# A change to a kernel

A Trainium2 kernel in raw Bass for eight cores. Each change is traced through the code before it is run; then its result is given, and at the end why.

## The inputs

From the reference program:

~~~python
kernel_name = 'mk_macaron_d1_jaxref_2048_7c9bac'
def setup_inputs(seed: int = 0):
    np.random.seed(seed)
    _w = jnp.asarray
    def _L0_attn_setup():
        import jax, jax.numpy as jnp
        import numpy as np
        import math
        EMBED_DIM = 2048
        NUM_HEADS = 32
        GROUPS = 4
        HEAD_DIM = EMBED_DIM // NUM_HEADS
        HPG = NUM_HEADS // GROUPS
        key = jax.random.key(seed)
        k_x, k_wq, k_bq, k_wkv, k_bkv = jax.random.split(key, 5)
        B, L = (4, 4096)
        scale = 1.0 / math.sqrt(EMBED_DIM)
        return {'x': jax.random.normal(k_x, (B, L, EMBED_DIM), dtype=jnp.float32), 'Wq': jax.random.normal(k_wq, (EMBED_DIM, EMBED_DIM), dtype=jnp.float32) * scale, 'bq': jax.random.normal(k_bq, (EMBED_DIM,), dtype=jnp.float32) * 0.01, 'Wkv': jax.random.normal(k_wkv, (EMBED_DIM, 2 * HEAD_DIM * GROUPS), dtype=jnp.float32) * scale, 'bkv': jax.random.normal(k_bkv, (2 * HEAD_DIM * GROUPS,), dtype=jnp.float32) * 0.01}
    _L0_attn_in = _L0_attn_setup()
    def _L0_ffn_setup():
        import jax, jax.numpy as jnp
        import numpy as np
        ZERO_POINT = 128.0
        def _dequant(wq, scale):
            return (wq.astype(jnp.float32) - ZERO_POINT) * scale[:, None]
        key = jax.random.key(seed)
        ks = jax.random.split(key, 7)
        H, I = (2048, 8192)
        B, S = (2, 2048)
        hidden_state = jax.random.normal(ks[0], (B, S, H), dtype=jnp.float32)
        gate_w = jax.random.randint(ks[1], (I, H), 0, 256, dtype=jnp.int32)
        up_w = jax.random.randint(ks[2], (I, H), 0, 256, dtype=jnp.int32)
        down_w = jax.random.randint(ks[3], (H, I), 0, 256, dtype=jnp.int32)
        gate_scale = jax.random.uniform(ks[4], (I,), dtype=jnp.float32) * 0.02
        up_scale = jax.random.uniform(ks[5], (I,), dtype=jnp.float32) * 0.02
        down_scale = jax.random.uniform(ks[6], (H,), dtype=jnp.float32) * 0.02
        return {'hidden_state': hidden_state, 'gate_w': gate_w, 'gate_scale': gate_scale, 'up_w': up_w, 'up_scale': up_scale, 'down_w': down_w, 'down_scale': down_scale}
    _L0_ffn_in = _L0_ffn_setup()
    _d = {
        "L0_attn_x": _L0_attn_in["x"],
        "L0_attn_Wq": _L0_attn_in["Wq"],
        "L0_attn_bq": _L0_attn_in["bq"],
        "L0_attn_Wkv": _L0_attn_in["Wkv"],
        "L0_attn_bkv": _L0_attn_in["bkv"],
        "L0_ffn_gate_w": _L0_ffn_in["gate_w"],
        "L0_ffn_gate_scale": _L0_ffn_in["gate_scale"],
        "L0_ffn_up_w": _L0_ffn_in["up_w"],
        "L0_ffn_up_scale": _L0_ffn_in["up_scale"],
        "L0_ffn_down_w": _L0_ffn_in["down_w"],
        "L0_ffn_down_scale": _L0_ffn_in["down_scale"],
    }
    _x0 = _d["L0_attn_x"]
    _d["L0_attn_x"] = jax.random.normal(jax.random.fold_in(jax.random.key(seed), 1), (1, 16384, 2048), dtype=_x0.dtype)
    del _x0
    return _d
~~~

## The kernel

This version passes the check below. Parts that the changes do not touch are left out, as marked.

~~~python
import contextlib
import numpy as np
import concourse.bass as bass
import concourse.mybir as mybir
from concourse.bass_utils import run_bass_kernel_spmd
F32 = mybir.dt.float32
BF16 = mybir.dt.bfloat16
F16 = mybir.dt.float16
I32 = mybir.dt.int32
AF = mybir.ActivationFunctionType
ALU = mybir.AluOpType
N_CORES = 8
T, D, I, G, HD = 2048, 2048, 8192, 4, 64
TT = 1024
HT = TT // 2
KB = D // 128
NCK = 4
IB = I // 128 // NCK
NP = IB // 2
SLAB = 16 * 128
CST = 3 * NP
NS = NCK * CST
SETW = 7 * 1024
NR = 4
GH = D // HD
EPS = 1e-5
GU_PROD = ((0, 0, 0, True), (1, 5, 4, True), (2, 4, 3, True), (0, 1, 1, False),
           (3, 2, 5, True), (2, 6, 2, False), (3, 3, 6, False))
DN_PROD = ((1, 5, 0, True), (0, 4, 1, True), (2, 6, 4, True), (1, 3, 3, False),
# ... lines 30 to 36 stand in the diff
    [("kv", g) for g in range(4)] + [("q", b) for b in range(10)] + [("ln", 0), ("ln", 1)]
    + [("q", b) for b in range(10, 16)],
)
ATT_FROM = (0, 2, 4, 5, 7, 8, 10, 12, 13, 15, 16)
A_ATT = {4 + i: range(ATT_FROM[i], ATT_FROM[i + 1]) for i in range(10)}
A_P1 = ({p: range(4 * p, 4 * p + 4) for p in range(8)},
        {p: range(2 * r.start, 2 * r.stop) for p, r in A_ATT.items()})
A_P2 = ({p: range(4 * p - 52, 4 * p - 48) for p in range(13, 21)},
        {16: range(0, 4), 17: range(4, 8), 18: range(8, 12), 19: range(12, 16), 20: range(16, 24), 21: range(24, 32)})
C_GS, C_US, C_DS, C_BQ, C_BKV, C_IND = 0, 64, 128, 144, 160, 164
C_N = C_IND + 16 * GH
C_ONE, C_DS2 = C_N, C_N + 128
CON_N = C_DS2 + 16
def set_number(f, c, w):
    return f * NS + c * CST + w
def from_ints(s):
    return s < NS
def kept(s):
    return s < NS
INT_ORDER = {s: n for n, s in enumerate(s for s in range(2 * NS) if from_ints(s))}
LOADS, INT_LOADS, STORES = {}, {}, {}
for _s in range(4 * NS):
# ... lines 59 to 61 left out
    STORES[_s] = 16 * sum(kept(z) for z in _same)
def sums_done(s):
    c, w = divmod(s, CST)
    if w < 2 * NP:
        return 64 * c + 3 * (w + 1), 32 * c + w + 1
    return 64 * c + 48 + 2 * (w - 2 * NP + 1), 32 * c + 16 + 2 * (w - 2 * NP + 1)
# ... lines 68 to 72 left out
def for_ffn(n):
    return n in (0, 1, 4, 5)
def unit(n, half, u):
    if half == 0 and in_ffn(n):
        return u % 16, u // 16
    if half == 1 and for_ffn(n):
# ... lines 79 to 94 left out
def host_prep(x, Wq, bq, Wkv, bkv, gw, gs, uw, us, dw, ds):
    x = np.asarray(x, dtype=np.float32).reshape(N_CORES, 2, TT, KB, 128)
    xt = np.ascontiguousarray(x.transpose(0, 1, 3, 4, 2))
    wint = np.empty((NCK, CST, 128, 2, 16, 128), dtype=np.int32)
    for m, W in enumerate((gw, uw)):
        s = slab_layout(np.asarray(W)).reshape(NCK, 2, NP, 128, 16, 128)
        wint[:, m:2 * NP:2] = s.transpose(0, 2, 3, 1, 4, 5)
    s = slab_layout(np.asarray(dw)).reshape(2, NP, 128, NCK, 16, 128)
    wint[:, 2 * NP:] = s.transpose(3, 1, 2, 0, 4, 5)
# ... lines 104 to 116 left out
    shared = dict(wint=wint.reshape(NS, 128, 2 * SLAB),
# ... lines 118 to 120 left out
def build_program():
    nc = bass.Bass("TRN2", target_bir_lowering=False)
    d_x = nc.dram_tensor("x", [2, KB, 128, TT], F32, kind="ExternalInput").ap()
    d_wint = nc.dram_tensor("wint", [NS, 128, 2 * SLAB], I32, kind="ExternalInput").ap()
    d_watt = nc.dram_tensor("watt", [20, 128, SLAB], F32, kind="ExternalInput").ap()
    d_con = nc.dram_tensor("con", [128, C_N], F32, kind="ExternalInput").ap()
    d_xo = nc.dram_tensor("xo", [2, KB, 128, TT], F32, kind="ExternalOutput").ap()
    d_wb = nc.dram_tensor("wb", [NS, 128, 2 * SLAB], BF16, kind="Internal").ap()
    d_y = nc.dram_tensor("y", [4, 128, 8 * HT], BF16, kind="Internal").ap()
    d_at = nc.dram_tensor("at", [2, GH, TT], F32, kind="Internal").ap()
    with contextlib.ExitStack() as stack:
        e = stack.enter_context
        Z = e(nc.sbuf_tensor("Z", [128, 112 * HT], BF16))
        WS = e(nc.sbuf_tensor("WS", [128, 3 * SETW], BF16))
        STG = e(nc.sbuf_tensor("STG", [128, 3 * 1024], F32))
        SG = e(nc.sbuf_tensor("SG", [128, 7 * HT], F32))
        RES = e(nc.sbuf_tensor("RES", [128, NR * TT], F32))
        MR = e(nc.sbuf_tensor("MR", [128, 2 * TT], F32))
        CON = e(nc.sbuf_tensor("CON", [128, CON_N], F32))
        PS = e(nc.psum_tensor("PS", [128, 4096], F32))
        zb, ws, stg, sg, res, mr, con, ps = (X[:] for X in (Z, WS, STG, SG, RES, MR, CON, PS))
        zh = Z[:].bitcast(F16)
        zf = Z[:].bitcast(F32)
        wh = WS[:].bitcast(F16)
        stg_b = STG[:].bitcast(BF16)
        stg_h = STG[:].bitcast(F16)
# ... lines 147 to 153 stand in the diff
                     "lx0 lx1 lx2 lx3 yst0 yst1 yst2 yst3 yld ls1 lsq ls2 lps lmn lms lst lve lsd lrs lxc lny yct "
                     "akv adk apr psc as8 ad0 aex arc aat ats abl0 abl1 amu aou").split():
            sem[name] = e(nc.semaphore(name))
        def yc(q, k):
            o = (q * 8 + k) * HT
            return zh[:, o:o + HT]
        def ya(n, k, t):
            o = (0 if n == 2 else 56 * HT) + k * TT + t * HT
            return zb[:, o:o + HT]
        def hc(q, j):
            o = 56 * HT + (j * 7 + q) * HT
            return zb[:, o:o + HT]
        def kk_ap(g):
            o = 48 * 256 + g * TT if g < 2 else 88 * 256 + (g - 2) * TT
            return zf[:, o:o + TT]
        def vv_ap(a, g):
            o = (32 if a == 0 else 96) * 256 + g * TT
            return zf[:, o:o + TT]
        def x0_ap(k, t):
            if k < 14:
                o = 56 * 256 + k * TT + t * HT
                return zf[:, o:o + HT]
            o = (k - 14) * TT + t * HT
            return res[:, o:o + HT]
        def sg_ap(i):
            return sg[:, i * HT:(i + 1) * HT]
        s1, g11, up_u, up_v, ga_u, ga_v, ga_c = (sg_ap(i) for i in range(7))
        att = sg[:, 4 * HT:6 * HT]
        def sq_ap(n, i):
            return stg[:, 2 * TT + i * HT:2 * TT + (i + 1) * HT]
        def x_ap(n, half, u):
            if n == 0:
                return x0_ap(*unit(n, half, u))
            if (n, half) == (4, 0):
                return res_ap(128 + u // 2, u % 2, u % 2 + 1)
# ... lines 189 to 194 stand in the diff
        def y_mem(n, u):
            k, t = unit(n, 1, u)
            if for_ffn(n):
                return d_y[((0, 3), (1, 2))[k // 8][t]][:, (k % 8) * HT:(k % 8 + 1) * HT]
            o = (k % 4) * TT + t * HT
            return d_y[k // 4][:, o:o + HT]
        def mean(t):
            return mr[:, t * HT:(t + 1) * HT]
        def rstd(t):
            return mr[:, TT + t * HT:TT + (t + 1) * HT]
        def wq_ap(s, i, view):
            o = (s % 3) * SETW + i * 1024
            return view[:, o:o + 1024]
        def view_of(s):
            return wh if s % CST < 2 * NP else ws
        def raw_ap(s):
            o = (s % 3) * SETW
            return ws[:, o:o + 2 * SLAB]
# ... lines 213 to 217 left out
        def pair(p):
            return ps[:, p * TT:(p + 1) * TT]
        def out_q(f, c, p, which):
            return (0, 64, 160, 224)[f] + 16 * c + 2 * p + which
        def res_ap(q, t0, t1):
            o = (q % NR) * TT
            return res[:, o + t0 * HT:o + t1 * HT]
        def gac_done(q):
            return 16 * (q // NR + 1)
        def gac_wait_all(E, count):
            for r in range(NR):
                E.wait_ge(sem[f"gac{r}"], 16 * ((count - r + NR - 1) // NR))
        with nc.Block() as block:
            @block.sync
            def _(sync):
                def x_load(n, half, u):
                    k, t = unit(n, half, u)
                    r = x_ring(n)
                    if u >= r:
                        if half == 0:
                            sync.wait_ge(sem["ls1"], 32 * n + u - r + 1)
                            sync.wait_ge(sem["lsq"], 32 * n + u - r + 1)
                        else:
                            sync.wait_ge(sem["lny"], 32 * n + u - r + 1)
                    elif half == 0:
                        sync.wait_ge(sem["lny"], 32 * n)
                    else:
                        sync.wait_ge(sem["ls1"], 32 * n + 32)
                        sync.wait_ge(sem["lsq"], 32 * n + 32)
                    if half == 0 and u == 0:
                        if n == 2:
                            gac_wait_all(sync, 64)
                        if n == 3:
                            gac_wait_all(sync, 128)
                            sync.wait_ge(sem["hup"], 4 * 64)
                        if n == 5:
                            gac_wait_all(sync, 160)
                            sync.wait_ge(sem["aou"], 32)
                    if n == 4 and u == 0:
                        gac_wait_all(sync, 144)
                    src = d_x if n == 1 else d_xo
                    sync.dma_start(out=x_ap(n, half, u), in_=src[LN_TILE[n], k][:, t * HT:(t + 1) * HT]).then_inc(
                        sem[f"lx{u % r}"], 16)
                def y_store(n, u):
                    sync.wait_ge(sem["lny"], 32 * n + u + 1)
                    mem = y_mem(n, u)
                    src = stg_b[:, 4 * TT + (u % 4) * HT:4 * TT + (u % 4 + 1) * HT]
                    sync.dma_start(out=mem, in_=src).then_inc(sem[f"yst{u % 4}"], 16)
                def y_loads(n, f):
                    for r in range(4):
                        sync.wait_ge(sem[f"yst{r}"], 128 * (Y_ORDER[n] + 1))
                    sync.wait_ge(sem["pmd"], 7 * set_number(f, 3, 2 * NP))
                    for q in range(4):
                        o = ((0, 1, 2, 5)[q] if for_ffn(n) else q) * 8 * HT
                        sync.dma_start(out=zb[:, o:o + 8 * HT], in_=d_y[q]).then_inc(sem["yld"], 16)
                def xa_load(b):
                    q = 128 + b
                    sync.wait_ge(sem[f"gac{q % NR}"], gac_done(q - NR))
                    if b >= NR:
# ... lines 277 to 285 stand in the diff
                    else:
                        sync.wait_ge(sem["pmd"], 7 * (s - 2))
                    if s < 3 * NS:
                        k = s % NS if kept(s % NS) else NS + s % NS
                        sync.wait_ge(sem[f"wst{k % 3}"], STORES[k])
                    sync.dma_start(out=raw_ap(s), in_=d_wb[s % NS]).then_inc(sem[f"wld{s % 3}"], 16)
                def weights(s):
# ... lines 293 to 300 stand in the diff
                        sync.dma_start(out=d_at[a], in_=ab[0:GH, TT:2 * TT]).then_inc(sem["ats"], 16)
                        sync.wait_ge(sem["ats"], 16 * (a + 1))
                    if b >= 2:
                        sync.wait_ge(sem["aou"], 16 * a + b - 1)
                    o = (b % 2) * TT
                    for h in range(2):
                        row = d_at[a, 2 * b + h:2 * b + h + 1].broadcast_to([64, TT])
                        sync.dma_start(out=ab[64 * h:64 * h + 64, o:o + TT], in_=row).then_inc(
                            sem[f"abl{b % 2}"], 16)
                sync.dma_start(out=con[:, 0:C_N], in_=d_con).then_inc(sem["cld"], 16)
# ... lines 311 to 317 stand in the diff
                        for p in range(22):
                            for u in A_P1[0].get(p, ()):
                                x_load(3, 0, u)
                            for u in A_P2[0].get(p, ()):
                                x_load(3, 1, u)
                        for b in range(NR):
                            xa_load(b)
                        spread(0, 0)
                        spread(0, 1)
                        for b in range(2, 16):
                            spread(0, b)
                            if b + 2 < 16:
                                xa_load(b + 2)
                        for u in range(16):
                            x_load(4, 1, u)
                        load(2 * NS)
                        for u in range(16, 20):
                            x_load(4, 1, u)
                        load(2 * NS + 1)
                        for u in range(20, 32):
                            x_load(4, 1, u)
# ... lines 339 to 357 stand in the diff
                                if w == 17:
                                    y_loads(n, f)
                gac_wait_all(sync, 288)
            @block.tensor
            def _(tensor):
                def products(s, base, table, moving, before):
                    view = view_of(s)
                    for i, (b, wq, mv, opens) in enumerate(table):
                        w = wq_ap(s, wq, view)
                        for k in range(8):
                            before(i, k)
                            mm = tensor.matmul(bank(base + b), w[:, k * 128:(k + 1) * 128], moving(mv, k),
# ... lines 370 to 372 left out
                def gate_up(f, c, j, m):
# ... lines 374 to 376 left out
                    n = F_PHASE[f]
                    first = c == 0 and j == 0 and m == 0
                    def banks_free():
# ... lines 380 to 387 left out
                        elif P > 0:
                            d = P - 2 + m
                            tensor.wait_ge(sem["dne"], 6 * (d + 1))
                            tensor.wait_ge(sem["dna"], 4 * d + 2)
# ... lines 392 to 395 left out
                    def before(i, k):
                        if i == 0:
# ... lines 398 to 402 left out
                            if first and n not in Y_ORDER:
                                tensor.wait_ge(sem["lny"], 32 * n + 4 * k + 1)
# ... lines 405 to 418 left out
                def down(f, c, p):
                    s = set_number(f, c, 2 * NP + p)
                    d = 32 * f + 8 * c + p
                    last = 32 * f + 8 * c + 7
                    def before(i, k):
                        if k == 0 and i == 0:
                            tensor.wait_ge(sem["wcs"], sums_done(s)[0])
                            if p >= 2:
                                tensor.wait_ge(sem["dne"], 6 * (d - 1))
                                tensor.wait_ge(sem["dna"], 4 * (d - 2) + 2)
# ... lines 429 to 454 left out
                def feed_forward(f):
                    for c in range(NCK):
                        for j in range(NP):
                            gate_up(f, c, j, 0)
                            gate_up(f, c, j, 1)
                        for p in range(NP):
                            down(f, c, p)
                        if f < 3 and c in (1, 2):
                            d = 32 * f + 8 * c + 7
                            tensor.wait_ge(sem["dne"], 6 * d + 4)
                            tensor.wait_ge(sem["dna"], 4 * d + 2)
                            ln_half(F_PHASE[f] + 1, c - 1, 4)
# ... lines 467 to 473 left out
                def score(a, b):
# ... lines 475 to 477 left out
                    o = (b % 2) * TT
# ... lines 479 to 484 left out
                def attention(a):
# ... lines 486 to 488 left out
                    else:
                        tensor.wait_ge(sem["lny"], 32 * (n + 1))
                    if a == 0:
                        tensor.wait_ge(sem["dne"], 6 * 64)
                        tensor.wait_ge(sem["dna"], 4 * 64)
# ... lines 494 to 514 left out
                tensor.wait_ge(sem["cld"], 16)
                tensor.wait_ge(sem["cds"], 2)
                ln_half(0, 0, 4)
                ln_half(0, 1, 6)
                feed_forward(0)
                feed_forward(1)
                attention(0)
                attention(1)
                feed_forward(2)
                feed_forward(3)
            @block.scalar
            def _(scalar):
                def convert(s, quarters):
                    for r in quarters:
                        scalar.wait_ge(sem[f"wli{s % 3}"], INT_LOADS[s])
                        scalar.activation(out=wq_ap(s, r, view_of(s)), in_=wq_ap(s, r, view_of(s)),
                                          func=AF.Copy, bias=-128.0).then_inc(sem["cvt"], 1)
# ... lines 532 to 540 stand in the diff
                        scalar.wait_ge(sem[f"x0{k // 2}"], 32)
                    elif n == 4:
                        scalar.wait_ge(sem["aou"], k + 1)
                    else:
                        scalar.wait_ge(sem[f"lx{u % x_ring(n)}"], X_LOADS[n, 0, u])
                    if u == 0 and n in (2, 3, 5):
                        for r in range(4):
                            scalar.wait_ge(sem[f"yst{r}"], 128 * (1 if n == 2 else 2))
                    if k == 0:
                        if n > 0:
                            scalar.wait_ge(sem["lny"], 32 * n)
                        dst = rstd(t)
                    else:
                        if u >= 2:
                            scalar.wait_ge(sem["ls2"], 32 * n + u - 1)
                        dst = sq_ap(n, u % 2)
                    scalar.activation(out=dst, in_=x_ap(n, 0, u), func=AF.Square).then_inc(sem["lsq"], 1)
# ... lines 558 to 563 left out
                def gate(f, c, j):
# ... lines 565 to 568 left out
                    if stats:
                        mean_of(F_PHASE[f] + 1, c - 2, 4)
                    if j > 0:
                        scalar.wait_ge(sem["hup"], 4 * (P - 1) + 3)
                    elif f == 2 and c == 0:
                        scalar.wait_ge(sem["psc"], 32)
                    elif P > 0:
                        scalar.wait_ge(sem["dne"], 6 * (P - 1) + 1)
                    scalar.wait_ge(sem["pmd"], 7 * s + 1)
                    scalar.activation(out=s1, in_=bank(0), func=AF.Copy).then_inc(sem["s1c"], 1)
                    convert_rest(s)
                    if stats:
                        deviation(F_PHASE[f] + 1, c - 2)
                    scalar.wait_ge(sem["pmd"], 7 * s + 4)
                    if P > 0:
                        scalar.wait_ge(sem["hup"], 4 * (P - 1) + 1)
# ... lines 585 to 590 stand in the diff
                    scalar.activation(out=ga_c, in_=ga_c, func=AF.Silu, scale=lo).then_inc(sem["gsl"], 1)
                    scalar.wait_ge(sem["ued"], 5 * g + 5)
                    scalar.activation(out=ga_u, in_=ga_u, func=AF.Silu, scale=hi).then_inc(sem["gsl"], 1)
                    convert_first(s)
                def up(f, c, j):
                    s = set_number(f, c, 2 * j + 1)
                    g = 2 * (32 * f + 8 * c + j) + 1
                    scalar.wait_ge(sem["ued"], 5 * (g - 1) + 1)
# ... lines 599 to 604 stand in the diff
                    d = 32 * f + 8 * c + p
                    b0 = 4 * (p % 2)
                    if p == 0:
                        scalar.wait_ge(sem["hup"], 4 * d + 32)
                    else:
                        scalar.wait_ge(sem["dne"], 6 * (d - 1) + 1)
# ... lines 611 to 619 stand in the diff
                    scalar.wait_ge(sem["dne"], 6 * d + 3)
                    scalar.activation(out=res_ap(q1, 0, 1), in_=bank(b0 + 1), func=AF.Copy, scale=hi).then_inc(
                        sem["dna"], 1)
                    scalar.wait_ge(sem["dne"], 6 * d + 4)
                    scalar.activation(out=res_ap(q0, 1, 2), in_=bank(b0), func=AF.Copy, scale=lo).then_inc(
                        sem["dna"], 1)
                    scalar.wait_ge(sem["dne"], 6 * d + 5)
                    scalar.activation(out=res_ap(q1, 1, 2), in_=res_ap(q1, 1, 2), func=AF.Copy, scale=hi).then_inc(
                        sem["dna"], 1)
                    scalar.wait_ge(sem["dne"], 6 * d + 6)
                    scalar.activation(out=res_ap(q0, 0, 1), in_=res_ap(q0, 0, 1), func=AF.Copy, scale=lo).then_inc(
                        sem["dna"], 1)
                    convert_first(s)
                def scores(a):
# ... lines 634 to 636 left out
                    else:
                        scalar.wait_ge(sem["lny"], 32 * 3)
                    scalar.activation(out=ab[0:GH, 0:TT], in_=ps[0:GH, 3072:4096], func=AF.Copy,
                                      scale=1.0 / 8.0).then_inc(sem["as8"], 1)
                def exponential(a):
                    scalar.wait_ge(sem["ad0"], a + 1)
                    scalar.activation(out=ab[0:GH, 0:TT], in_=ab[0:GH, TT:2 * TT], func=AF.Exp).then_inc(
                        sem["aex"], 1)
                scalar.wait_ge(sem["cld"], 16)
                scalar.activation(out=con[:, C_DS2:C_DS2 + 16], in_=con[:, C_DS:C_DS + 16], func=AF.Copy,
                                  scale=0.5).then_inc(sem["cds"], 1)
                for u in range(32):
                    square(0, u)
                    if u % 4 == 3 and u >= 15:
                        convert(0, ((2, 3, 0, 1, None)[(u - 15) // 4],) if u < 31 else ())
                mean_of(0, 0, 4)
# ... lines 653 to 658 stand in the diff
                        for a in range(2):
                            for pos, (what, m) in enumerate(A_POS[a]):
                                if a == 1 and pos == 1:
                                    exponential(0)
                                if what == "kv":
                                    scalar.wait_ge(sem["wfa"], 20 * a + m + 1)
                                    if a == 1:
                                        scalar.wait_ge(sem["apr"], 16)
                                    for p0, dst in ((0, kk_ap(m)), (64, vv_ap(a, m))):
                                        scalar.activation(
                                            out=dst[p0:p0 + 64], in_=pair(pos % 3)[p0:p0 + 64],
                                            func=AF.Identity,
# ... lines 671 to 677 left out
                                for u in A_P1[a].get(pos, ()):
                                    square(3 + a, u)
# ... lines 680 to 683 left out
                    for c in range(NCK):
                        for j in range(NP):
# ... lines 686 to 689 left out
                        for p in range(NP):
                            down(f, c, p)
            @block.vector
            def _(vector):
                def sums(n, u):
                    k, t = unit(n, 0, u)
                    x = x_ap(n, 0, u)
                    if n == 0:
                        vector.wait_ge(sem[f"x0{k // 2}"], 32)
                    elif n == 4:
                        vector.wait_ge(sem["aou"], k + 1)
                    else:
                        vector.wait_ge(sem[f"lx{u % x_ring(n)}"], X_LOADS[n, 0, u])
                    if k == 0:
                        if n > 0:
                            vector.wait_ge(sem["lxc"], 32 * n)
                        vector.tensor_copy(mean(t), x).then_inc(sem["ls1"], 1)
                        vector.wait_ge(sem["lsq"], 32 * n + u + 1)
                        vector.sem_inc(sem["ls2"], 1)
                        return
                    vector.wait_ge(sem["ls1"], 32 * n + u)
                    vector.tensor_add(mean(t), mean(t), x).then_inc(sem["ls1"], 1)
                    vector.wait_ge(sem["lsq"], 32 * n + u + 1)
                    vector.wait_ge(sem["ls2"], 32 * n + u)
                    vector.tensor_add(rstd(t), rstd(t), sq_ap(n, u % 2)).then_inc(sem["ls2"], 1)
# ... lines 715 to 736 left out
                def scale(n, u):
# ... lines 738 to 743 left out
                    elif for_ffn(n):
# ... lines 745 to 747 left out
                    vector.tensor_mul(dst, x_ap(n, 1, u), rstd(t)).then_inc(sem["lny"], 1)
                def normalise(n, units):
                    for u in units:
# ... lines 751 to 755 left out
                        if for_ffn(n) and n not in Y_ORDER and u % 4 == 3:
                            vector.wait_ge(sem["lny"], 32 * n + u + 1)
# ... lines 758 to 766 left out
                def arrived(s, quarters):
                    if from_ints(s):
                        vector.wait_ge(sem["cvt"], 4 * INT_ORDER[s] + quarters)
                    else:
                        vector.wait_ge(sem[f"wld{s % 3}"], LOADS[s])
                def sums_apart(s, step):
                    v = view_of(s)
                    before = sums_done(s)[0]
                    if s % CST < 2 * NP:
# ... lines 776 to 794 left out
                def sums_in_place(s):
                    v = view_of(s)
                    if kept(s):
                        vector.wait_ge(sem[f"wst{s % 3}"], STORES[s])
                    if s % CST < 2 * NP:
# ... lines 800 to 803 left out
                def next_sums(s, step):
                    if s + 1 < 4 * NS and s + 1 != 2 * NS:
# ... lines 806 to 860 left out
                def slot_free(q):
                    if q >= NR:
                        vector.wait_ge(sem[f"gac{q % NR}"], gac_done(q - NR))
                def down(f, c, p, between):
                    s = set_number(f, c, 2 * NP + p)
                    d = 32 * f + 8 * c + p
                    a, b, cc, dd = (bank(4 * (p % 2) + i) for i in range(4))
                    q1, q0 = out_q(f, c, p, 0), out_q(f, c, p, 1)
                    A, B = res_ap(q1, 1, 2), res_ap(q0, 0, 1)
# ... lines 870 to 876 left out
                    slot_free(q0)
                    vector.tensor_sub(B, cc, A).then_inc(sem["dne"], 1)
                    for step in range(3):
                        next_sums(s, step)
                    between()
                    vector.wait_ge(sem["pmd"], 7 * s + 4)
                    vector.wait_ge(sem["dne"], 6 * d + 2)
                    vector.tensor_add(B, b, B).then_inc(sem["dne"], 1)
                    vector.wait_ge(sem["pmd"], 7 * s + 5)
                    vector.tensor_sub(A, a, A).then_inc(sem["dne"], 1)
                    vector.wait_ge(sem["pmd"], 7 * s + 6)
                    vector.wait_ge(sem["dne"], 6 * d + 4)
# ... lines 889 to 894 stand in the diff
                        vector.wait_ge(sem["adk"], 128 * (a + 1))
                    vector.wait_ge(sem["wfa"], 20 * a + 5 + b)
                    if 16 * a + b >= 2:
                        vector.wait_ge(sem["psc"], 16 * a + b - 1)
                    vector.scalar_tensor_tensor(
                        out=sg[:, o:o + TT], in0=pair(p), scalar=con[:, C_BQ + b:C_BQ + b + 1],
                        in1=kk_ap(b // 4), op0=ALU.add, op1=ALU.mult).then_inc(sem["apr"], 1)
                def softmax(a):
                    vector.wait_ge(sem["as8"], a + 1)
                    vector.tensor_sub(ab[0:GH, TT:2 * TT], ab[0:GH, 0:TT], ab[0:GH, 0:TT]).then_inc(
                        sem["ad0"], 1)
                    vector.wait_ge(sem["aex"], a + 1)
                    vector.reciprocal(ab[0:GH, TT:2 * TT], ab[0:GH, 0:TT]).then_inc(sem["arc"], 1)
                    vector.wait_ge(sem["arc"], a + 1)
                    vector.tensor_mul(ab[0:GH, TT:2 * TT], ab[0:GH, TT:2 * TT], ab[0:GH, 0:TT]).then_inc(
                        sem["aat"], 1)
                def attend(a, b):
# ... lines 912 to 915 left out
                    if a == 1:
                        vector.tensor_mul(res_ap(q, 0, 2), ab[:, (b % 2) * TT:(b % 2 + 1) * TT],
                                          vv_ap(a, b // 4)).then_inc(sem["aou"], 1)
                        return
                    vector.tensor_mul(att, ab[:, (b % 2) * TT:(b % 2 + 1) * TT], vv_ap(a, b // 4)).then_inc(
                        sem["amu"], 1)
                    vector.wait_ge(sem["amu"], b + 1)
                    vector.wait_ge(sem[f"xa{b % NR}"], 16 * (b // NR + 1))
                    vector.tensor_add(res_ap(q, 0, 2), res_ap(q, 0, 2), att).then_inc(sem["aou"], 1)
                vector.memset(ones, 1.0).then_inc(sem["cds"], 1)
                for u in range(32):
                    sums(0, u)
# ... lines 928 to 934 left out
                for f in range(4):
                    n = F_PHASE[f] + 1
                    if f == 2:
                        for a in range(2):
                            if a == 0:
                                vector.wait_ge(sem["pmd"], 7 * 2 * NS)
                            for pos, (what, m) in enumerate(A_POS[a]):
                                if what == "q":
                                    score_product(a, m, pos % 3)
                                if a == 1:
                                    if pos == 1:
                                        softmax(0)
                                    for b in A_ATT.get(pos, ()):
                                        attend(0, b)
                                        sums(4, 2 * b)
                                        sums(4, 2 * b + 1)
                                else:
                                    for u in A_P1[0].get(pos, ()):
                                        sums(3, u)
# ... lines 954 to 959 left out
                        for step in range(3):
                            sums_apart(2 * NS, step)
                    for c in range(NCK):
                        for j in range(NP):
                            if j == 0 and (f, c) not in ((0, 0), (2, 0)):
                                vector.wait_ge(sem["pmd"], 7 * set_number(f, c, 0))
                            if j == 0 and f == 2 and c == 0:
                                vector.wait_ge(sem["wfa"], 40)
                            stats = j == 0 and f < 3 and c in (2, 3)
                            if stats:
                                variance(n, c - 2, 4)
                            gate_up(f, c, j, 0)
                            if stats:
                                inverse(n, c - 2)
# ... lines 974 to 982 stand in the diff
                                if j == 0:
                                    softmax(1)
                                elif j < 5:
                                    attend(1, 4 * j - 2)
# ... lines 987 to 1002 stand in the diff
                    if s >= 3:
                        gpsimd.wait_ge(sem["pmd"], 7 * (s - 2))
                    o = (s % 3) * SETW
                    gpsimd.dma_start(out=view_of(s)[:, o:o + 2 * SLAB], in_=d_wint[s % NS]).then_inc(
                        sem[f"wli{s % 3}"], 16)
                def accumulate(q, tile, d):
                    gpsimd.dma_start(out=d_xo[tile, d], in_=res_ap(q, 0, 2),
                                     accum_op=ALU.add).then_inc(sem[f"gac{q % NR}"], 16)
                def outputs(f, c, p):
# ... lines 1012 to 1021 stand in the diff
                    else:
                        gpsimd.wait_ge(sem["wfa"], z - 8 if z < 36 else z - 2)
                    gpsimd.dma_start(out=wa_ap(z), in_=d_watt[z % 20]).then_inc(sem[f"wla{a_ring(z)}"], 16)
                int_load(0)
                int_load(1)
                for f in range(4):
                    if f == 2:
                        z = 0
                        for a in range(2):
                            for pos, (what, m) in enumerate(A_POS[a]):
                                if what != "ln":
                                    if 9 <= z + 7 < 36:
# ... lines 1034 to 1037 left out
                                if a == 1:
                                    for b in A_ATT.get(pos, ()):
                                        gpsimd.wait_ge(sem["aou"], b + 1)
                                        gpsimd.dma_start(out=d_xo[0, b], in_=res_ap(128 + b, 0, 2)).then_inc(
                                            sem[f"gac{b % NR}"], 16)
                    for c in range(NCK):
                        for w in range(CST):
                            s = set_number(f, c, w)
                            if s + 2 < 2 * NS and from_ints(s + 2):
                                int_load(s + 2)
                            if f == 2 and c == 0 and 2 <= w < 10:
                                for b in (2 * w - 4, 2 * w - 3):
                                    gpsimd.wait_ge(sem["aou"], 16 + b + 1)
                                    accumulate(144 + b, 1, b)
                            if w == 0 and c > 0:
                                outputs(f, c - 1, NP - 1)
                            if w > 2 * NP:
                                outputs(f, c, w - 2 * NP - 1)
# ... lines 1056 to 1058 left out
                    outputs(f, 3, NP - 1)
# ... lines 1060 to 1074 left out
~~~

## The check

Each version is built for the chip and then run in the instruction-level simulator with its race detector on. The run must end, and the outputs must be finite and agree with the reference within bounds. A version can fail by a data race, a semaphore race, a deadlock, NaN or inf, wrong values, a read of memory that it has not written, or a refusal by the build. The simulator fills memory that was never written with NaN and refuses most reads of bytes that still belong to an earlier tile.

## Change 1, to the kernel above

~~~diff
--- before.py
+++ after.py
@@ -30,7 +30,7 @@
            (0, 0, 2, False), (2, 2, 5, False), (3, 1, 6, True))
 LN_TILE = (0, 1, 0, 1, 0, 1)
 F_PHASE = (0, 1, 4, 5)
-P1_AT = (0, 3, 6, 8, 10, 12, 14, 15, 16)
+P1_SET = 4
 A_POS = (
     [("kv", g) for g in range(4)] + [("q", b) for b in range(6)] + [("ln", 0), ("ln", 1)]
     + [("q", b) for b in range(6, 16)],
@@ -147,7 +147,7 @@
         ones = con[:, C_ONE:C_ONE + 128]
         ab = stg[:, 0:2 * TT]
         sem = {}
-        for name in ("cld cds x00 x01 x02 x03 x04 x05 x06 x07 xcp xa0 xa1 xa2 xa3 "
+        for name in ("cld cds x00 x01 x02 x03 x04 x05 x06 x07 xi0 xi1 xad xa0 xa1 xa2 xa3 "
                      "wli0 wli1 wli2 cvt wst0 wst1 wst2 wld0 wld1 wld2 "
                      "wla0 wla1 wla2 wla3 wla4 wla5 wla6 wla7 wla8 wcs wc3 pmd wfa "
                      "s1c ued gsl hup hcb dne dna gac0 gac1 gac2 gac3 "
@@ -189,6 +189,8 @@
             if n in (3, 4):
                 return sg_ap(4 + u % 3)
             return stg[:, (u % 4) * HT:(u % 4 + 1) * HT]
+        def xi_ap(e):
+            return stg[:, (e % 2) * TT:(e % 2 + 1) * TT]
         def y_ap(n, u):
             o = 4 * TT + (u % 4) * HT
             return (stg_h if for_ffn(n) else stg_b)[:, o:o + HT]
@@ -277,9 +279,6 @@
                         sync.wait_ge(sem["ls1"], 32 * 4 + 2 * (b - NR) + 2)
                         sync.wait_ge(sem["lsq"], 32 * 4 + 2 * (b - NR) + 2)
                     sync.dma_start(out=res_ap(q, 0, 2), in_=d_xo[0, b]).then_inc(sem[f"xa{b % NR}"], 16)
-                def keep(s):
-                    sync.wait_ge(sem["cvt"], 4 * INT_ORDER[s] + 4)
-                    sync.dma_start(out=d_wb[s % NS], in_=raw_ap(s)).then_inc(sem[f"wst{s % 3}"], 16)
                 def load(s):
                     if 2 * NS <= s < 2 * NS + 3:
                         sync.wait_ge(sem["wfa"], (30, 33, 40)[s - 2 * NS])
@@ -293,8 +292,14 @@
                     n = s + 2
                     if n < 4 * NS and not 2 * NS <= n < 2 * NS + 2 and not from_ints(n):
                         load(n)
-                    if s + 1 < 2 * NS and kept(s + 1):
-                        keep(s + 1)
+                def x_first(f, e):
+                    if f == 1 and e < 2:
+                        sync.wait_ge(sem["lny"], 32 * 2)
+                    q = 16 * f + e
+                    if q >= 2:
+                        sync.wait_ge(sem["xad"], q - 1)
+                    d = e // 2 + 8 * (e % 2 == 0)
+                    sync.dma_start(out=xi_ap(e), in_=d_x[f, d]).then_inc(sem[f"xi{e % 2}"], 16)
                 def spread(a, b):
                     if b == 0:
                         sync.wait_ge(sem["aat"], a + 1)
@@ -311,7 +316,6 @@
                 for k in range(KB):
                     dst = zf[:, 56 * 256 + k * TT:56 * 256 + (k + 1) * TT] if k < 14 else res[:, (k - 14) * TT:(k - 13) * TT]
                     sync.dma_start(out=dst, in_=d_x[0, k]).then_inc(sem[f"x0{k // 2}"], 16)
-                keep(0)
                 for f in range(4):
                     n = F_PHASE[f] + 1
                     if f == 2:
@@ -339,19 +343,21 @@
                     for c in range(NCK):
                         for w in range(CST):
                             weights(set_number(f, c, w))
-                            if f < 2 and c == 0 and w < KB:
-                                sync.dma_start(out=d_xo[f, w], in_=d_x[f, w]).then_inc(sem["xcp"], 16)
+                            if f < 2 and c == 0 and w >= 2 * NP:
+                                x_first(f, 2 * w - 4 * NP)
+                                x_first(f, 2 * w - 4 * NP + 1)
                             if f == 2 and c == 0 and 2 <= w < 10:
                                 spread(1, 2 * w - 4)
                                 spread(1, 2 * w - 3)
-                            p = w - 2 * NP
-                            if f < 3 and c in (1, 2) and p >= 0:
-                                for u in range(P1_AT[p], P1_AT[p + 1]):
-                                    x_load(n, 0, 16 * (c - 1) + u)
+                            if f < 3 and c in (1, 2) and 0 <= w - P1_SET + 2 < 16:
+                                x_load(n, 0, 16 * (c - 1) + w - P1_SET + 2)
+                            if f < 3 and c == 2 and w == CST - 1:
+                                x_load(n, 1, 0)
+                                x_load(n, 1, 1)
                             if f < 3 and c == 3:
-                                if p < 0:
-                                    x_load(n, 1, 2 * w)
-                                    x_load(n, 1, 2 * w + 1)
+                                if w < 15:
+                                    x_load(n, 1, 2 * w + 2)
+                                    x_load(n, 1, 2 * w + 3)
                                 if 1 <= w <= 16:
                                     y_store(n, 2 * w - 2)
                                     y_store(n, 2 * w - 1)
@@ -532,9 +538,17 @@
                 def convert_first(s):
                     if s + 2 < 2 * NS and from_ints(s + 2):
                         convert(s + 2, (2, 3))
+                def keep(s):
+                    scalar.wait_ge(sem["cvt"], 4 * INT_ORDER[s] + 4)
+                    scalar.dma_start(out=d_wb[s % NS], in_=raw_ap(s)).then_inc(sem[f"wst{s % 3}"], 16)
                 def convert_rest(s):
                     if s + 1 < 2 * NS and from_ints(s + 1):
                         convert(s + 1, (0, 1))
+                        if kept(s + 1):
+                            keep(s + 1)
+                def norm_square(f, c, w):
+                    if f < 3 and c in (1, 2) and 0 <= w - P1_SET < 16:
+                        square(F_PHASE[f] + 1, 16 * (c - 1) + w - P1_SET)
                 def square(n, u):
                     k, t = unit(n, 0, u)
                     if n == 0:
@@ -585,6 +599,7 @@
                     lo = con[:, C_GS + 16 * c + j:C_GS + 16 * c + j + 1]
                     hi = con[:, C_GS + 16 * c + j + 8:C_GS + 16 * c + j + 9]
                     scalar.activation(out=g11, in_=bank(0), func=AF.Silu, scale=lo).then_inc(sem["gsl"], 1)
+                    norm_square(f, c, 2 * j)
                     scalar.wait_ge(sem["ued"], 5 * g + 3)
                     scalar.activation(out=ga_v, in_=ga_v, func=AF.Silu, scale=hi).then_inc(sem["gsl"], 1)
                     scalar.wait_ge(sem["ued"], 5 * g + 4)
@@ -599,6 +614,7 @@
                     scalar.wait_ge(sem["pmd"], 7 * s + 1)
                     scalar.activation(out=s1, in_=bank(4), func=AF.Copy).then_inc(sem["s1c"], 1)
                     convert_rest(s)
+                    norm_square(f, c, 2 * j + 1)
                     convert_first(s)
                 def down(f, c, p):
                     s = set_number(f, c, 2 * NP + p)
@@ -611,9 +627,7 @@
                     scalar.wait_ge(sem["pmd"], 7 * s + 1)
                     scalar.activation(out=s1, in_=bank(b0 + 1), func=AF.Copy).then_inc(sem["s1c"], 1)
                     convert_rest(s)
-                    if f < 3 and c in (1, 2):
-                        for u in range(P1_AT[p], P1_AT[p + 1]):
-                            square(F_PHASE[f] + 1, 16 * (c - 1) + u)
+                    norm_square(f, c, 2 * NP + p)
                     lo = con[:, C_DS2 + p:C_DS2 + p + 1]
                     hi = con[:, C_DS2 + p + 8:C_DS2 + p + 9]
                     q1, q0 = out_q(f, c, p, 0), out_q(f, c, p, 1)
@@ -653,6 +667,7 @@
                 mean_of(0, 1, 6)
                 deviation(0, 0)
                 deviation(0, 1)
+                keep(0)
                 convert(1, (2, 3))
                 for f in range(4):
                     if f == 2:
@@ -889,6 +904,16 @@
                     vector.tensor_add(A, cc, A).then_inc(sem["dne"], 1)
                     vector.wait_ge(sem["pmd"], 7 * s + 7)
                     vector.tensor_add(B, dd, B).then_inc(sem["dne"], 1)
+                def add_tile(f, p):
+                    for which in range(2):
+                        e = 2 * p + which
+                        q = out_q(f, 0, p, which)
+                        vector.wait_ge(sem["dna"], 4 * (32 * f + p) + 3 + which)
+                        vector.wait_ge(sem[f"xi{e % 2}"], 16 * (8 * f + p + 1))
+                        vector.tensor_add(res_ap(q, 0, 2), res_ap(q, 0, 2), xi_ap(e)).then_inc(sem["xad"], 1)
+                def norm_unit(f, c, w):
+                    if f < 3 and c in (1, 2) and 0 <= w - P1_SET < 16:
+                        sums(F_PHASE[f] + 1, 16 * (c - 1) + w - P1_SET)
                 def score_product(a, b, p):
                     o = (b % 2) * TT
                     if b == 0:
@@ -974,9 +999,11 @@
                             if f == 2 and c == 0 and 1 <= j < 5:
                                 attend(1, 4 * j - 4)
                                 attend(1, 4 * j - 3)
+                            norm_unit(f, c, 2 * j)
                             if f < 3 and c == 3:
                                 normalise(n, range(4 * j, 4 * j + 2))
                             gate_up(f, c, j, 1)
+                            norm_unit(f, c, 2 * j + 1)
                             if f < 3 and c == 3:
                                 normalise(n, range(4 * j + 2, 4 * j + 4))
                             if f == 2 and c == 0:
@@ -987,16 +1014,16 @@
                                     attend(1, 4 * j - 1)
                         for p in range(NP):
                             def between():
-                                if f == 3:
-                                    return
-                                if c in (1, 2):
-                                    for u in range(P1_AT[p], P1_AT[p + 1]):
-                                        sums(n, 16 * (c - 1) + u)
-                                if c == 3 and p >= 4 and for_ffn(n):
+                                if f < 2 and c == 0 and p > 0:
+                                    add_tile(f, p - 1)
+                                norm_unit(f, c, 2 * NP + p)
+                                if f < 3 and c == 3 and p >= 4 and for_ffn(n):
                                     vector.wait_ge(sem["yld"], 64 * (Y_ORDER[n] + 1))
                                     combine_y(n, 2 * p - 8)
                                     combine_y(n, 2 * p - 7)
                             down(f, c, p, between)
+                        if f < 2 and c == 0:
+                            add_tile(f, NP - 1)
             @block.gpsimd
             def _(gpsimd):
                 def int_load(s):
@@ -1012,10 +1039,12 @@
                     for which in range(2):
                         q = out_q(f, c, p, which)
                         d = p + 8 * (1 - which)
-                        if f < 2 and c == 0 and p == 0 and which == 0:
-                            gpsimd.wait_ge(sem["xcp"], 256 * (f + 1))
-                        gpsimd.wait_ge(sem["dna"], 4 * (32 * f + 8 * c + p) + 3 + which)
-                        accumulate(q, f % 2, d)
+                        if f < 2 and c == 0:
+                            gpsimd.wait_ge(sem["xad"], 16 * f + 2 * p + which + 1)
+                            gpsimd.dma_start(out=d_xo[f, d], in_=res_ap(q, 0, 2)).then_inc(sem[f"gac{q % NR}"], 16)
+                        else:
+                            gpsimd.wait_ge(sem["dna"], 4 * (32 * f + 8 * c + p) + 3 + which)
+                            accumulate(q, f % 2, d)
                 def attention_slab(z):
                     if z < 9:
                         gpsimd.wait_ge(sem["pmd"], 7 * (2 * NS - 2 + z // 3))
~~~

### Trace

1. The hunks in order.
   - `P1_AT` becomes `P1_SET = 4`.
   - Semaphore `xcp` goes; `xi0`, `xi1` and `xad` come.
   - `xi_ap(e)` is two slots of 1024 fp32 columns in `stg[:, 0:2048]`.
   - `keep` leaves the sync queue, both in `weights` and for set 0, and moves to the scalar queue.
   - `x_first` loads d_x tiles into `xi_ap`.
   - The DRAM-to-DRAM copy of x into xo goes.
   - The norm loads become one per set. The second-half loads start at c=2, w=23.
   - `norm_square` (scalar) and `norm_unit` (vector) spread the squares and sums over sets w=4..19.
   - `add_tile` (vector) adds x into RES.
   - `outputs` writes xo plainly for f<2, c=0, after `xad`.

2. Constants. IB=16, NP=8, CST=24, NS=96, TT=1024, HT=512. `from_ints` and `kept` are both s<96, so only f=0 converts and stores weights; f=1 loads them back from d_wb.

3. `keep` on scalar. Does it read finished bytes? Startup converts set 0 in four pieces, so cvt=4, and `keep(0)` waits 4. `convert(1, (2, 3))` and then `convert(1, (0, 1))` in `convert_rest(0)` bring cvt to 8, and `keep(1)` waits 4*1+4=8. The last is s=95: it waits 384, the total. The wait covers ACT's own writes. The in-place writer still waits `wst` in `sums_in_place`, and `load` waits `wst` too. ScalarE is one of the two HWDGE issuers in the Trainium skill's DMA page, and the copy has neither cast nor accumulate. The move is legal. It does remove a wait from sync: `keep(s + 1)` held sync on `cvt` in every f=0 set. Step 7 takes that up.

4. `x_first` and `add_tile`, pairing. For e=2p+which, the load takes d = p + 8*(which==0), equal to `d = p + 8 * (1 - which)` in `outputs`. Slot e%2 is `which`, and the count 16*(8f+p+1) is right: first 16, middle (f=0, p=4) 80, last (f=1, p=7) 256. The reload wait for q=16f+e is `xad` >= q-1, so q-2, the previous user of the slot, has been added. With one load in flight per `xi` semaphore, no wait can be met by another increment. The add waits dna 4d+3 for q1 (its two halves are the first and third increments) and 4d+4 for q0. This closes.

5. RES slots, and a possible cycle. Down p reuses the slots of down p-2. `add_tile(p-2)` stands in `between` of down p-1, before `slot_free` of down p in vector order. gpsimd writes after `xad` 16f+2p+which+1, and that write raises `gac`. The dna that `add_tile(p-1)` needs comes from scalar's previous down, which waits only on vector work already issued. No cycle. At c=1, accumulates onto the same xo tile follow `slot_free(q)`, whose `gac` count covers q-16, so the plain write has landed. All 16 tiles d are written, so no xo byte is missed.

6. The spread norm. Sync loads unit w-2, and scalar and vector use unit w-4: w=2..17 against w=4..19, 16 units each. A load of unit v at w=v+2 needs sums of v-4, done at w=v. A square of v needs `ls2` for units up to v-2, which vector handled two sets earlier. `sums` needs `lsq` of the same unit; scalar issues it in the same set, after `g11`. The `gate_up` lines are partly left out, but the printed waits give no cycle. The second half: u=0,1 at c=2, w=23, then 2w+2 and 2w+3 for w=0..14, ending at 31. Each of the 32 units is loaded once.

7. Shared memory. `xi_ap` covers `stg[:, 0:2048]`. For n=1, 2 and 5, `x_ap` ends in `return stg[:, (u % 4) * HT:(u % 4 + 1) * HT]`: the same 2048 columns. Can a norm load for n=1 overtake the last `add_tile` of f=0? Sync's stream in f=0, c=0:
   - w=23: `x_first(0, 14)` waits `xad` >= 13 and loads columns 0:1024.
   - w=23: `x_first(0, 15)` waits `xad` >= 14 (adds of e=0..13) and loads columns 1024:2048.
   - c=1, w=0 and 1: `weights(24)` and `weights(25)`. n=26 and 27 are `from_ints`, so no load, and the keep is gone: no wait at all.
   - c=1, w=2: `x_load(n, 0, 0)` with n=1.

   The body of `x_load` is printed whole. u=0 is below the ring, half is 0, so the wait is `sync.wait_ge(sem["lny"], 32 * n)`, that is 32: the completion of n=0. f=0's own gates consume that normalised tile, so the value was reached before the downs. The `gac_wait_all` branches are for n=2, 3, 5 and 4, none for n=1. The DMA into columns 0:512 therefore starts with only adds 0..13 known to be done.

8. What still uses those columns? The load of e=14 into 0:1024 has no completion wait on sync, and the add of e=14 reads `xi_ap(14)` in `add_tile(0, 7)`, after the whole down loop and after `dna` 4*7+3. The two loads have different semaphores, `xi0` and `lx0`. The Trainium skill's DMA page says that two DMAs through one engine or queue are not ordered and that only the completion semaphore orders them. So there is an unordered write-write pair (e=14's load and unit 0's load) and an unordered write-read pair (unit 0's load and the add of e=14).

9. Does another wait close it? Unit 1 writes 512:1024 under the same `lny` wait. Units 2 and 3 write 1024:2048, where e=15 lives. Unit 4 is the first to wait on `ls1` and `lsq`, too late. The old pacing through `cvt` at c=1 (keep(27) waits 112, reached after `pmd` 7*26+1) is gone from sync. The `xad` waits stop at 14 in f=0; the next is in f=1. Nothing closes it. Sync passes as soon as add 13 is done, during down 7, while add 14 waits for the end of down 7: the overlap arises on the ordinary schedule.

10. The same place in f=1. `x_load(2, 0, 0)` follows `weights`, which loads n=s+2 and waits `pmd` 7*s. At c=1, w=2, s=122, so set 121 is complete, and its sums were issued by vector after `add_tile(1, 7)`. That pacing covers f=1. At its start, `x_first(1, 0)` waits `lny` 64, so n=1's reads of `stg` are over. Only f=0 is open.

11. The first `x_first(0, 0)` has no wait. For n=0 the printed use of `stg` is `sq_ap`, from column 2048 up; any scratch in the left-out lines is not judged. `ab` comes later, in attention.

12. Weighing. The counts, tile pairing, RES reuse, scalar stores and norm order all hold. The fault is the `stg` columns shared by `xi_ap` and the n=1 ring: with `keep` gone from sync, nothing orders the loads of units 0..3 after the adds of e=14 and 15. It is met near the end of c=0 in f=0. It would also corrupt the residual, but the race detector should see the unordered accesses first. The forecast is a data race.

Verdict before the run: it fails with a data race (chance of passing: 4 in 100).

### Result

The version failed with a data race.

~~~text
RaceCondition: Single-core race (core 0)
WRITE(STG) without proper synchronization with prior op WRITE(STG) that updates xi0 to 128, but this WRITE only waited on xi0 >= 112. Both are SDMA packets (numbered per (queue, engine) ring, over the whole run, in the order their producers registered them): prior is packets on HWDGE queue of SP (qSPDynamicHW) engines 0,1,2,3,4,5,6,7,8,9,10,11,12,13,14,15 (#31 on engine 0); current is packets on HWDGE queue of SP (qSPDynamicHW) engines 0,1,2,3,4,5,6,7,8,9,10,11,12,13,14,15 (#33 on engine 0): same ring (engine 0), but no packet from #31 up to (not including) #33 carries DMB or WB, and a bit on  [cut]
Prior Instruction I-90 :  SP DMACopy out=[dt.float32@STG_set:[[3072, 128], [1, 1024]]] in=[dt.float32@x_set+1966080:[[1024, 128], [1, 1024]]] queue=qSPDynamicHW mode=Copy oob_is_err=True cce_op=AluOpType.bypass single_packet=False ant_dge_precooked=True  update:S[xi0]+=16
Current Instruction I-94 :  SP DMACopy out=[dt.float32@STG_set:[[3072, 128], [1, 512]]] in=[dt.float32@x_set+2097152:[[1024, 128], [1, 512]]] queue=qSPDynamicHW mode=Copy oob_is_err=True cce_op=AluOpType.bypass single_packet=False ant_dge_precooked=True  update:S[lx0]+=16
~~~

## Trying a fix

Steps 7 to 9 found this fault: I-90 is `x_first(0, 14)`, whose load brings `xi0` to 128, and I-94 is `x_load(1, 0, 0)` on `lx0`, whose sync path knows only `xi0` >= 112, through `xad`. The message is cut after "a bit on". A repair must make sync wait for the last adds.

~~~diff
--- before.py
+++ after.py
@@ -248,4 +248,6 @@
                         sync.wait_ge(sem["lsq"], 32 * n + 32)
                     if half == 0 and u == 0:
+                        if n in (1, 2):
+                            sync.wait_ge(sem["xad"], 16 * n)
                         if n == 2:
                             gac_wait_all(sync, 64)
~~~

`xad` >= 16 follows the adds of e=14 and e=15, each after its `xi` load, so units 0 to 3 find all 2048 columns free. For n=2 the count 32 states directly what step 10 derives through `pmd`. Both counts complete in `add_tile(f, NP - 1)`, which needs no later sync work, so no cycle arises. What remains is a hidden fault in the spread norm or in left-out scratch use; a pass is the likelier outcome. Chance of passing: 77 in 100.

The patched version passed the check.

The run confirms the cure on the simulator; the patched version was not run on a chip. At n=1 the wait for 16 is stricter than units 0 and 1 need: they need only the add of e=14, count 15, yet wait for e=15 too. The wait for 32 at n=2 was not tested alone, so the run does not prove that f=1 needs it. No other printed place shows the same slip.

## Why change 1 failed

The rule is that a load into reused bytes must be ordered after the last read and the last write of the old contents. The Trainium skill's DMA page says that, even on one queue, a later DMA may run before an earlier one has finished writing, so the completion of the old load must be reached too; each add waits for its own load and supplies both. Before the change `xi_ap` did not exist, so these columns had no such second user.

On a chip, add 14 could read the next tile's x. That outcome is not run.

The trace in hindsight. Steps 7 and 8 decided it; the message confirms the write-write pair of step 8. The write-read pair with add 14 is not reported, and the patched version orders it too.

Step 3, "in every f=0 set", is false: in `weights(95)` s+1 is 96, and `kept(96)` is false because 96 is not below NS = 96, so only 95 of the 96 sets held sync there.

Step 5, "waits only on vector work already issued", is too narrow: scalar's `down` also waits `pmd` 7*s+1 and, inside `convert`, `wli`. Its conclusion of no cycle stands, since the patched version ran to its end.

Step 6, "in the same set, after `g11`", holds for `gate` only; in `up` and `down` `norm_square` follows `convert_rest`.

Step 10 leans on the vector `gate_up`, which is left out. The patched version waits `xad` 32 there as well, so the result leaves its claim open. Step 9's first waiting unit 4 rests on `x_ring`, also left out.

To carry over. When a change gives a scratch buffer a second user, or removes a wait from the queue that loads it, check that something orders the next user's first loads after the last write and the last read of the old contents. The next user's own ring counter does not cover them.
